# A change to a kernel

A Trainium2 kernel in raw Bass. Each change is traced through the code before it is run; then its result is given, and at the end why.

## The inputs

From the reference program:

~~~python
kernel_name = 'mk_decoder_postln_d1_seqx_r4_3c1b0a'
~~~

The reference program's inputs, by name, type and shape:

~~~text
x: float32 [16, 256, 256]
ctx_1024: float32 [16, 256, 256]
L0_attn_Wq: float32 [256, 256]
L0_attn_bq: float32 [256]
L0_attn_Wk: float32 [256, 256]
L0_attn_bk: float32 [256]
L0_attn_Wv: float32 [256, 256]
L0_attn_bv: float32 [256]
L0_attn_Wo: float32 [256, 256]
L0_attn_bo: float32 [256]
L0_xattn_in_proj_w: float32 [768, 256]
L0_xattn_in_proj_b: float32 [768]
L0_xattn_out_proj_w: float32 [256, 256]
L0_xattn_out_proj_b: float32 [256]
L0_ffn_router_weight: float32 [32, 256]
L0_ffn_router_bias: float32 [32]
L0_ffn_gate_w: float32 [32, 128, 256]
L0_ffn_up_w: float32 [32, 128, 256]
L0_ffn_down_w: float32 [32, 256, 128]
L0_ffn_shared_gate_w: float32 [256, 256]
L0_ffn_shared_up_w: float32 [256, 256]
L0_ffn_shared_down_w: float32 [256, 256]
~~~

## The kernel

This version passes the check below. Parts that the changes do not touch are left out, as marked.

~~~python
import numpy as np
import concourse.bass as bass
from concourse import mybir
from contextlib import ExitStack
import functools
P = 128
D = 256
DK = D // P
S = 256
T = S // P
H, HD = 16, 16
CH = 64
NP = H // 2
E, EI = 32, 128
GRP, GE = 4, E // 4
TOPK, TOPG = 4, 2
# ... lines 17 to 23 left out
YS = 4
FT = 2
STEPS = 12
QR = P // 4
VW = 2 * 2 * HD
SEMAPHORES = (
    "a_gb", "a_hbT", "a_hg", "a_norm", "a_num", "a_pTb", "a_pr", "a_prT", "a_q", "a_row", "a_sc", "a_sha", "a_shb", "a_tanh",
    "a_v", "a_vo", "a_x1", "a_x1T", "a_x2", "a_x2T", "a_xbT", "a_z", "g_frs", "g_iota", "g_pow1", "g_pow2", "g_rs1",
    "g_rs2", "g_xc", "g_xc2", "ld_cT", "ld_const", "ld_hs", "ld_qk", "ld_vo", "ld_w", "ld_wq", "ld_we", "ld_x", "ld_xT",
    "p_av1", "p_av2", "p_den", "p_down", "p_gu", "p_hbT", "p_k", "p_out2", "p_pTa", "p_pTb", "p_prT", "p_q", "p_rank",
    "p_router", "p_s1", "p_s2", "p_setup", "p_sg", "p_spread", "p_su", "p_sum", "p_tab", "p_vo", "p_x1T", "p_x2T",
    "p_xbT", "p_z", "st_hs", "st_zrow", "v_adr", "v_fve", "v_h1", "v_hb", "v_hb1", "v_hs", "v_key", "v_msel",
    "v_mx", "v_mxa", "v_mxb", "v_nblk", "v_nmr", "v_o", "v_onehot", "v_own", "v_place", "v_r", "v_rden", "v_rep", "v_route",
    "v_setup", "v_sha", "v_shb", "v_sum", "v_tab", "v_ve1", "v_ve2", "v_yb", "v_zrow",
    *(f"{n}{u}" for n in ("ld_f", "st_out") for u in range(STEPS)),
    *(f"{n}{u}" for n in ("st_rowa", "st_rowb") for u in range(2)),
    *(f"ld_row{u}" for u in range(ROWS)), *(f"st_y{u}" for u in range(YS)))
def quarters(rows, full):
    tails = range(E + 1)
# ... lines 43 to 55 left out
def shapes(nseq):
    n = nseq * S
    full = n * TOPK // P
    groups = -(-quarters(n * TOPK, full) // 8) * 2
# ... lines 60 to 67 left out
def constants(nseq):
# ... lines 69 to 88 left out
    at, out = 0, {}
# ... lines 90 to 94 left out
def build(nc, d, out):
    F32, I32 = mybir.dt.float32, mybir.dt.int32
    ALU, ACT, AX = mybir.AluOpType, mybir.ActivationFunctionType, mybir.AxisListType
    nseq = d["x"].shape[0]
    N, REGION, FULL, GROUPS = shapes(nseq)
    CC, _ = constants(nseq)
    TABLE = CC["number"][1]
# ... lines 102 to 108 left out
    with ctx:
# ... lines 110 to 114 left out
        bank = [banks[:, b, :] for b in range(8)]
        const = sb("const", [P, sum(w for _, w in CC.values())])
        def c(name, rows=P):
            at, w = CC[name]
            return const[0:rows, at:at + w]
# ... lines 120 to 124 left out
        w_shared_in = w_early[:, DK * 4 * D:].rearrange("p (k n) -> p k n", k=DK)
        w_mix = w_early[:, :].rearrange("p (q n) -> p q n", q=4)
        w_router = sb("w_router", [P, DK, E])
        bias_router = sb("bias_router", [P, E])
        w_shared_out = sb("w_shared_out", [P, DK, D])
        w_expert = sb("w_expert", [P, E, 3 * D])
# ... lines 131 to 144 left out
        nblk = sb("nblk", [E, 2])
# ... lines 146 to 150 left out
        macc = sb("macc", [P, T, E])
# ... lines 152 to 201 left out
        x2 = [sa(f"x2{u}", [P, T, D]) for u in range(2)]
        x2T = [sa(f"x2T{u}", [P, DK, S]) for u in range(2)]
        hs = [sa(f"hs{u}", [P, DK, S]) for u in range(2)]
        row = [sa(f"row{u}", [P, TOPK, T, RW]) for u in range(2)]
        sc = sa("sc", [P, T, E])
# ... lines 207 to 217 left out
        msel = sa("msel", [P, T, E])
# ... lines 219 to 233 left out
        past = sb("past", [E, TABLE])
        tab = sb("tab", [1, 4, TABLE])
# ... lines 236 to 256 left out
        SEM = {name: sem(name) for name in SEMAPHORES}
        def after(e, semaphore, value):
            if value > 0:
                e.wait_ge(semaphore, value)
# ... lines 261 to 267 left out
        def values(engine, row, n):
            _, v = nc.values_load_multi_w_load_instructions(
                tab_i[0:1, row, n:n + UNROLL], engines=[engine], min_val=0,
                max_val=(E * REGION - (P if n < FULL else QR), (E - 1) * 3 * D)[row],
                skip_runtime_bounds_check_because="the table is clamped to the experts and their regions for any counts")
            return {n + u: v[u] for u in range(UNROLL)}
        def quarter(g):
            return range(FULL + 4 * g, FULL + 4 * g + 4)
# ... lines 276 to 281 stand in the diff
            return e.transpose(o, i, ident)
        def pe_setup(e):
            e.wait_ge(SEM["v_zrow"], 1)
            for _ in range(5):
                e.matmul(bank[7][:, 0:D], zrow[:, 0:P], zrow[:, 0:D], start=True, stop=True)
            e.wait_ge(SEM["ld_qk"], 16 * 2)
# ... lines 288 to 300 left out
            e.wait_ge(SEM["ld_vo"], 16)
# ... lines 302 to 306 left out
        def pe_setup_out(e):
            e.wait_ge(SEM["ld_const"], 16 * 5)
# ... lines 309 to 314 left out
        def pe_z(e, i):
            e.wait_ge(SEM["ld_xT"], 16 * (i + 1))
# ... lines 317 to 321 left out
            m.then_inc(SEM["p_z"], 1)
# ... lines 323 to 361 left out
        def pe_v(e, i):
            e.wait_ge(SEM["ld_cT"], 16 * (i + 1))
# ... lines 364 to 378 left out
        def pe_scores2(e, i):
            e.wait_ge(SEM["a_q"], i + 1)
            after(e, SEM["v_ve1"], min(i + 2, nseq))
            for t in range(T):
                for hf in range(DK):
                    for a in range(2):
                        for j in range(4):
                            ch, rows = 2 * t + a, slice(32 * j, 32 * j + 32)
                            at = (t * DK + hf) * 2 * CH
# ... lines 388 to 418 left out
        def pe_av2(e, i):
# ... lines 420 to 422 left out
            for t in range(T):
                for g in range(DK):
                    for a in range(2):
                        at = slice(g * S + t * P + a * CH, g * S + t * P + (a + 1) * CH)
                        for j in range(4):
                            m = e.matmul(bank[6][32 * j:32 * j + 32, at], vM[i % 2][:, t, 4 * g + j, a * 2 * HD:(a + 1) * 2 * HD],
                                         own[t][:, 4 * g + j, a * CH:(a + 1) * CH], start=True, stop=True)
            m.then_inc(SEM["p_av2"], 1)
        def pe_spread(e, i):
            e.wait_ge(SEM["v_rden"], i + 1)
            for t in range(T):
                for a in range(2):
                    for g in range(DK):
                        at = slice(g * S + t * P + a * CH, g * S + t * P + (a + 1) * CH)
                        for j in range(4):
                            dims = (2 * t + a) * D + g * P + 32 * j
                            m = e.matmul(bank[3][32 * j:32 * j + 32, at], c("spread")[:, dims:dims + 32], rden[:, :],
# ... lines 440 to 446 left out
                                 start=k == 0, stop=k == DK - 1)
            m.then_inc(SEM["p_out2"], 1)
        def pe_x2T(e, i):
            e.wait_ge(SEM["a_x2"], i + 1)
# ... lines 451 to 464 stand in the diff
            after(e, SEM["a_vo"], min(i + 5, nseq))
# ... lines 466 to 480 stand in the diff
            e.wait_ge(SEM["v_msel"], i + 1)
            f = lambda a: a[:, :, :].rearrange("p t x -> p (t x)")
# ... lines 483 to 493 stand in the diff
            e.wait_ge(SEM["v_nblk"], 1)
            e.matmul(bank[7][0:E, 1:3], c("upto", E), nblk[:, :], start=True, stop=True).then_inc(SEM["p_tab"], 1)
# ... lines 496 to 504 stand in the diff
            for q in range(4):
                m = e.matmul(bank[7][q * QR:(q + 1) * QR, FULL:FULL + GROUPS], c("ones", 1)[:, 0:QR],
                             tab[:, 3, FULL + q:TABLE:4], start=True, stop=True)
            m.then_inc(SEM["p_tab"], 1)
        def pe_xbT(e, s):
# ... lines 510 to 512 left out
            m.then_inc(SEM["p_xbT"], 1)
        def pe_gu(e, s):
# ... lines 515 to 521 left out
            if kind == "Q":
                e.wait_ge(SEM["ld_wq"], 64 * (g + 1))
            for k in range(DK if kind == "Q" else 0):
                for q in range(4):
                    at = k * P + q * QR
# ... lines 527 to 529 left out
        def pe_hbT(e, s):
            e.wait_ge(SEM["v_hb"], s + 1)
            transpose(e, bank[2 + s % 4][:, 2 * EI:2 * EI + P], hb[s % 4][:, :]).then_inc(SEM["p_hbT"], 1)
        def pe_down(e, s, w):
            kind, g = SLOTS[s]
            o = bank[6 + s % 2]
            if kind == "F":
                e.wait_ge(SEM["v_hb"], s + 1)
# ... lines 538 to 558 left out
        def pe_out(e):
# ... lines 560 to 566 left out
            e.wait_ge(SEM["ld_hs"], 16 * nseq)
# ... lines 568 to 582 left out
        def vec_out(e, ch):
            def sums(g):
# ... lines 585 to 588 left out
                e.tensor_tensor(part(g, 3), sum_rows(g), part(g, 3), ALU.add).then_inc(SEM["v_sum"], 1)
# ... lines 590 to 596 left out
                e.tensor_scalar(fve[u][:, 0:n], fag[u][:, 0:n, 1], TOPK * TOPK * LN_EPS, None, ALU.add).then_inc(SEM["v_fve"], 1)
# ... lines 598 to 607 left out
        def pool_out(e):
            for g, (j, n) in enumerate(OUTS):
                u = g % STEPS
                e.wait_ge(SEM["v_fve"], g + 1)
                e.tensor_tensor(frs[u][:, 0:n], fve[u][:, 0:n], fhalf[:, 0:n], ALU.pow).then_inc(SEM["g_frs"], 1)
        def act_out(e):
            for g, (j, n) in enumerate(OUTS):
                u = g % STEPS
                e.wait_ge(SEM["v_nmr"], g + 1)
                for t in range(n):
                    m = e.activation(f4[u][:, t, 0, :], f4[u][:, t, 3, :], ACT.Identity, scale=frs[u][:, t:t + 1],
# ... lines 619 to 622 left out
                    .then_inc(SEM[f"st_out{u}"], 16)
            for u in range(STEPS):
                e.wait_ge(SEM[f"st_out{u}"], 16 * ((len(OUTS) - 1 - u) // STEPS + 1))
        @blk.tensor
# ... lines 627 to 633 stand in the diff
                    pe_x2T(e, t - 4)
                if live(t):
                    pe_z(e, t)
                if live(t - 4):
                    pe_router(e, t - 4)
# ... lines 639 to 646 left out
                if live(t - 5):
                    pe_up(e, t - 5)
                if live(t - 2):
                    pe_pTa(e, t - 2)
                if live(t - 4):
                    pe_gate(e, t - 4)
# ... lines 653 to 671 left out
                    pe_spread(e, t - 2)
                if live(t - 1):
                    pe_q(e, t - 1)
                if live(t - 4):
# ... lines 676 to 684 stand in the diff
            pe_gu(e, 0)
            pe_xbT(e, 2)
            pe_gu(e, 1)
            for s in range(BLOCKS):
# ... lines 689 to 699 left out
        def copy(e, o, i, done):
            e.activation(o, i, ACT.Copy).then_inc(SEM[done], 1)
        def act_z(e, i):
            e.wait_ge(SEM["p_z"], i + 1)
            for k in range(DK):
                m = e.activation(zT[:, k, :], bank[5][:, k * S:(k + 1) * S], ACT.Identity, bias=g_bias[:, k, 0:1])
# ... lines 706 to 714 left out
        def act_v(e, i):
            for t in range(T):
                for hh in range(2):
                    for a in range(2):
                        rows = slice((a ^ hh) * CH, ((a ^ hh) + 1) * CH)
                        at = (2 * a + hh) * HD
# ... lines 721 to 723 left out
            m.then_inc(SEM["a_v"], 1)
# ... lines 725 to 730 left out
        def act_tanh(e, i):
            e.wait_ge(SEM["p_s1"], i + 1)
            for t in range(T):
                e.activation(t12[:, 0, t, :], bank[5][:, t * S:(t + 1) * S], ACT.Tanh, scale=0.5, bias=r_half[i % 2][:, t:t + 1])
                m = e.activation(t12[:, 1, t, :], bank[5][:, t * S:(t + 1) * S], ACT.Tanh, bias=r_sb[i % 2][:, t:t + 1])
            m.then_inc(SEM["a_tanh"], 1)
        def act_pr(e, i):
            e.wait_ge(SEM["v_mx"], i + 1)
            for t in range(T):
                m = e.activation(pr[:, t, :], t12[:, 0, t, :], ACT.Exp, scale=0.1, bias=nmx[:, t:t + 1],
                                 accum_out=den[i % 2][:, t:t + 1])
            m.then_inc(SEM["a_pr"], 1)
        def act_prT(e, i):
            e.wait_ge(SEM["p_prT"], i + 1)
            copy(e, prT[i % 2][:, :, :, :].rearrange("p a b c -> p (a b c)"), bank[5][:, :], "a_prT")
        def act_x1T(e, i):
            e.wait_ge(SEM["p_x1T"], i + 1)
# ... lines 748 to 754 stand in the diff
                m = e.activation(qT[:, k, :], bank[0][:, k * S:(k + 1) * S], ACT.Identity, bias=b_cross[:, k, 0:1])
            m.then_inc(SEM["a_q"], 1)
        def act_sha(e, i):
            e.wait_ge(SEM["v_sha"], i + 1)
            f = sha[:, :, :].rearrange("p j x -> p (j x)")
            e.activation(f, f, ACT.Exp, scale=HD ** -0.5).then_inc(SEM["a_sha"], 1)
        def act_shb(e, i):
            f = shb[:, :, :].rearrange("p j x -> p (j x)")
            e.activation(f, f, ACT.Exp, scale=HD ** -0.5).then_inc(SEM["a_shb"], 1)
# ... lines 764 to 770 left out
        def act_num(e, i):
            e.wait_ge(SEM["p_av2"], i + 1)
            copy(e, num[:, :, :].rearrange("p a b -> p (a b)"), bank[6][:, :], "a_num")
        def act_norm1(e, i):
            e.wait_ge(SEM["g_rs1"], i + 1)
            for t in range(T):
                m = e.activation(x1[i % 2][:, t, :], xc[:, t, :], ACT.Identity, scale=rs1[:, t:t + 1],
                                 bias=nmr1[:, t:t + 1])
            m.then_inc(SEM["a_x1"], 1)
        def act_row(e, i):
            after(e, SEM[f"st_rowa{i % 2}"], 16 * TOPK * (i // 2))
            after(e, SEM[f"st_rowb{i % 2}"], 16 * TOPK * (i // 2))
            e.activation(row[i % 2][:, :, :, 0:D],
                         x2[i % 2][:, :, :].rearrange("p (k t) d -> p k t d", k=1).to_broadcast([P, TOPK, T, D]), ACT.Copy)\
                .then_inc(SEM["a_row"], 1)
        def act_norm2(e, i):
            e.wait_ge(SEM["g_rs2"], i + 1)
            for t in range(T):
                m = e.activation(x2[i % 2][:, t, :], xc2[i % 2][:, t, :], ACT.Identity, scale=rs2[i % 2][:, t:t + 1],
                                 bias=nmr2[i % 2][:, t:t + 1])
# ... lines 791 to 802 stand in the diff
            copy(e, xbT[s % 2][:, :], bank[s % 2][:, 0:D], "a_xbT")
        def act_gb(e, s):
            e.wait_ge(SEM["p_gu"], s + 1)
            e.activation(gb[s % 4][:, :], bank[2 + s % 4][:, 0:EI], ACT.Tanh, scale=0.5).then_inc(SEM["a_gb"], 1)
        def act_hbT(e, s):
            g = SLOTS[s][1]
            e.wait_ge(SEM["p_hbT"], g + 1)
            copy(e, hbT[g % 2][:, :], bank[2 + s % 4][:, 2 * EI:2 * EI + P], "a_hbT")
        def act_wgu(e, s, w):
            kind, n = SLOTS[s]
            if kind == "F":
                if n % UNROLL == 0:
                    w.update(values(mybir.EngineType.Activation, 1, n))
                e.activation(wgu[s % WG][:, :], w_flat[:, bass.ds(w.pop(n), DK * D)], ACT.Copy)
        @blk.scalar
        def _(e):
# ... lines 819 to 825 stand in the diff
                    act_z(e, t)
                if live(t - 4):
                    act_sc(e, t - 4)
                if live(t - 1):
# ... lines 830 to 842 left out
                if live(t - 4):
                    act_gates(e, t - 4)
# ... lines 845 to 850 left out
                if live(t - 4):
                    act_row(e, t - 4)
# ... lines 853 to 855 left out
                    act_k(e, t)
                if live(t - 3):
                    act_norm2(e, t - 3)
                if live(t - 1):
# ... lines 860 to 865 stand in the diff
            act_wgu(e, 0, w)
            act_xbT(e, 0)
            act_wgu(e, 1, w)
            act_xbT(e, 1)
# ... lines 870 to 884 left out
        def vec_r(e, i, ch):
# ... lines 886 to 891 left out
            e.tensor_scalar(r_neg[i % 2][:, :], r_sb[i % 2][:, :], -1.0, None, ALU.mult).then_inc(SEM["v_r"], 1)
        def vec_th(e, i, ch):
# ... lines 894 to 902 left out
            e.tensor_tensor(nmx[:, :], mx[:, :], tenth_neg[:, :], ALU.mult).then_inc(SEM["v_mx"], 1)
        def stats(e, ch, stats, aggr, neg, ve, told, src):
# ... lines 905 to 911 left out
            e.tensor_scalar(ve[:, :], aggr[:, :, 1], LN_EPS, None, ALU.add).then_inc(SEM[told], 1)
        def vec_x1(e, i, ch):
            e.wait_ge(SEM["p_av1"], i + 1)
            e.wait_ge(SEM["g_xc"], i + 1)
# ... lines 916 to 943 left out
        def vec_o(e, i, ch):
# ... lines 945 to 947 left out
            e.tensor_tensor(f, bank[3][:, :], f, ALU.mult).then_inc(SEM["v_o"], 1)
        def vec_x2(e, i, ch):
            e.wait_ge(SEM["p_out2"], i + 1)
            e.wait_ge(SEM["g_xc2"], i + 1)
# ... lines 952 to 954 left out
        def vec_route(e, i, ch):
            e.wait_ge(SEM["a_sc"], i + 1)
            ch(e.tensor_scalar(sc[:, :, :], sc[:, :, :], 0.5, 0.5, ALU.mult, ALU.add))
            rb = bias_router[:, :].rearrange("p (a b) -> p a b", a=1).to_broadcast([P, T, E])
            ch(e.tensor_tensor(sfc[:, :, :], sc[:, :, :], rb, ALU.add))
            for t in range(T):
                for g in range(GRP):
                    m = e.max(g8[:, t, g, :], sfc[:, t, g * GE:(g + 1) * GE])
            ch(m)
            ch(e.tensor_tensor(gs[:, :, 0:GRP], g8[:, :, :, 0], g8[:, :, :, 1], ALU.add))
            for t in range(T):
                m = e.max(gm[:, t, :], gs[:, t, :])
            ch(m)
            ch(e.tensor_copy(gv[:, :, 0:TOPG], gm[:, :, 0:TOPG]))
            for t in range(T):
                m = e.match_replace(gr[:, t, :], gv[:, t, :], gs[:, t, :], BIG)
            ch(m)
            ch(e.tensor_scalar(gsel[:, :, :], gr[:, :, 0:GRP], BIG, None, ALU.is_ge))
            for t in range(T):
                m = e.tensor_tensor(tmp[:, t, 0:E].rearrange("p (a b) -> p a b", a=GRP),
                                    sfc[:, t, :].rearrange("p (a b) -> p a b", a=GRP),
                                    gsel[:, t, :].rearrange("p (a b) -> p a b", b=1).to_broadcast([P, GRP, GE]),
                                    ALU.mult)
            ch(m)
            ch(e.tensor_scalar(tmp[:, :, 0:E], tmp[:, :, 0:E], 0.0, None, ALU.add))
            for t in range(T):
                m = e.max(em[:, t, :], tmp[:, t, 0:E])
            ch(m)
            ch(e.tensor_copy(ev[:, :, 0:TOPK], em[:, :, 0:TOPK]))
            for t in range(T):
                m = e.match_replace(er[:, t, :], ev[:, t, :], tmp[:, t, :], BIG)
            m.then_inc(SEM["v_route"], 1)
        def vec_choice(e, i, ch):
            e.wait_ge(SEM["v_route"], i + 1)
            ch(e.tensor_scalar(msel[:, :, :], er[:, :, 0:E], BIG, None, ALU.is_ge))
            for t in range(1, T):
                ch(e.tensor_tensor(macc[:, t, :], macc[:, t - 1, :], msel[:, t - 1, :], ALU.add))
            ch(e.tensor_tensor(wraw[:, :, :], sc[:, :, :], msel[:, :, :], ALU.mult))
            ch(e.tensor_reduce(wsum[:, :], wraw[:, :, :], AX.X, ALU.add))
            ch(e.tensor_scalar(wsum[:, :], wsum[:, :], 1e-20, None, ALU.add))
            ch(e.reciprocal(wsum[:, :], wsum[:, :]))
            for t in range(T):
                m = e.tensor_scalar(wraw[:, t, :], wraw[:, t, :], wsum[:, t:t + 1], 0.5 * TOPK * ROUTE_SCALE,
                                    ALU.mult, ALU.mult)
            m.then_inc(SEM["v_msel"], 1)
# ... lines 1000 to 1010 stand in the diff
            start = c("region").rearrange("p (a b) -> p a b", a=1).to_broadcast([P, T, E])
            ch(e.tensor_tensor(key[:, :, :], rank, start, ALU.add))
            ch(e.tensor_tensor(macc[:, 0, :], macc[:, T - 1, :], msel[:, T - 1, :], ALU.add))
            ch(e.tensor_tensor(key[:, :, :], key[:, :, :], msel[:, :, :], ALU.mult))
            for t in range(T):
                m = e.max(slot[:, t, :], key[:, t, :])
            ch(m)
            ch(e.tensor_tensor(mine[:, :, :, :],
                               key[:, :, :].rearrange("p t (k x) -> p t k x", k=1).to_broadcast([P, T, TOPK, E]),
                               slot[:, :, 0:TOPK].rearrange("p t (k x) -> p t k x", x=1).to_broadcast([P, T, TOPK, E]),
                               ALU.is_equal))
            ch(e.tensor_tensor(mine[:, :, :, :], mine[:, :, :, :],
                               wraw[:, :, :].rearrange("p t (k x) -> p t k x", k=1).to_broadcast([P, T, TOPK, E]),
                               ALU.mult))
            after(e, SEM[f"st_rowa{i % 2}"], 16 * TOPK * (i // 2))
            after(e, SEM[f"st_rowb{i % 2}"], 16 * TOPK * (i // 2))
            e.wait_ge(SEM["a_row"], i + 1)
            e.tensor_scalar(idx[i % 2][:, :, :], slot[:, :, 0:TOPK], -1.0, None, ALU.add)
            e.tensor_scalar(row[i % 2][:, :, :, D + 1].bitcast(I32), row[i % 2][:, :, :, D + 1].bitcast(I32),
                            float(2 * T * TOPK), None,
                            ALU.add)
            e.tensor_reduce(row[i % 2][:, :, :, D].rearrange("p k t -> p t k"), mine[:, :, :, :], AX.X, ALU.add)\
                .then_inc(SEM["v_key"], 1)
        def vec_tables(e, ch):
# ... lines 1035 to 1037 left out
            e.wait_ge(SEM["p_tab"], 1)
            ch(e.tensor_copy(counts[:, :], bank[7][0:E, 0:1]))
            ch(e.tensor_scalar(cnt_i[:, :], c("round", E), counts[:, 0:1], None, ALU.add))
# ... lines 1041 to 1043 left out
            ch(e.scalar_tensor_tensor(over[:, :], place[:, E:E + 1], -4.0, place[:, E + 2:E + 3], ALU.mult, ALU.add))
            ch(e.scalar_tensor_tensor(order[:, :], over[:, :], 64.0, c("minus", E), ALU.mult, ALU.add))
            e.tensor_scalar(place[:, 0:E], ident[0:E, 0:E], order[:, 0:1], None, ALU.mult).then_inc(SEM["v_place"], 1)
            e.tensor_scalar(rows_full[:, :], place[:, E:E + 1], float(P), None, ALU.mult)
            e.wait_ge(SEM["p_tab"], 2)
            ch(e.tensor_scalar(above[:, :], bank[7][0:E, 8:8 + E], order[:, 0:1], None, ALU.is_gt))
            ch(e.tensor_reduce(rank[:, :], above[:, :], AX.X, ALU.add))
            ch(e.tensor_tensor(rank[:, :], bank[7][0:E, 8 + E:9 + E], rank[:, :], ALU.add))
            ch(e.scalar_tensor_tensor(nblk[:, 1:2], rank[:, :], float(FULL), over[:, :], ALU.is_ge, ALU.mult))
            ch(e.tensor_scalar(some[:, :], nblk[:, 1:2], 1.0, None, ALU.min))
            e.tensor_tensor(nblk[:, 0:1], place[:, E + 1:E + 2], some[:, :], ALU.subtract).then_inc(SEM["v_nblk"], 1)
            e.wait_ge(SEM["p_tab"], 3)
            ch(e.tensor_copy(upto[:, :], bank[7][0:E, 1:3]))
            e.tensor_tensor(start[:, :], upto[:, :], nblk[:, :], ALU.subtract)
            e.tensor_scalar(past[:, full], c("number", E)[:, full], upto[:, 0:1], None, ALU.is_ge)
            ch(e.tensor_scalar(past[:, tails], c("number", E)[:, tails], upto[:, 1:2], None, ALU.is_ge))
            e.scalar_tensor_tensor(onehot[:, full], c("number", E)[:, full], start[:, 0:1], past[:, full],
# ... lines 1061 to 1069 stand in the diff
            e.tensor_tensor(tab[:, 3, :], tab[:, 0, :], tab[:, 2, :], ALU.subtract)
            ch(e.tensor_tensor(tab[:, 0, :], tab[:, 0, :], tab[:, 2, :], ALU.min))
            ch(e.scalar_tensor_tensor(tab[:, 0, :], tab[:, 1, :], float(REGION), tab[:, 0, :], ALU.mult, ALU.add))
            e.tensor_scalar(tab_i[:, 0, :], tab[:, 0, :], float(P), None, ALU.add).then_inc(SEM["v_adr"], 1)
            e.tensor_scalar(tab_i[:, 1, :], tab[:, 1, :], float(3 * D), None, ALU.mult).then_inc(SEM["v_tab"], 1)
            e.wait_ge(SEM["p_tab"], 5)
            e.scalar_tensor_tensor(away[:, full], bank[7][:, full], c("part")[:, 0:1], c("nowhere")[:, full],
                                   ALU.is_gt, ALU.mult)
            ch(e.scalar_tensor_tensor(away[:, FULL:], bank[7][:, FULL:FULL + GROUPS], c("part32")[:, 0:1],
                                      c("nowhere")[:, FULL:], ALU.is_gt, ALU.mult))
        def vec_hb(e, s):
            e.wait_ge(SEM["a_gb"], s + 1)
            e.scalar_tensor_tensor(hb1[s % 2][:, :], gb[s % 4][:, :], 1.0, bank[2 + s % 4][:, 0:EI],
                                   ALU.add, ALU.mult).then_inc(SEM["v_hb1"], 1)
            e.wait_ge(SEM["v_hb1"], s + 1)
            e.tensor_tensor(hb[s % 4][:, :], hb1[s % 2][:, :], bank[2 + s % 4][:, EI:2 * EI], ALU.mult)\
                .then_inc(SEM["v_hb"], 1)
        def vec_idx(e, s):
            kind, n = SLOTS[s]
            at = n if kind == "F" else FULL + n
            e.wait_ge(SEM[f"ld_row{s % ROWS}"], loads(s))
            e.tensor_tensor(idcol[s % ROWS][:, :], rowsb[s % ROWS][:, D + 1:RW].bitcast(I32), away[:, at:at + 1],
                            ALU.max)
        def vec_yb(e, s):
            e.wait_ge(SEM["p_down"], s + 1)
            after(e, SEM[f"st_y{s % YS}"], 16 * (s // YS))
            e.scalar_tensor_tensor(yb[s % YS][:, :], bank[6 + s % 2][:, 0:D], rowsb[s % ROWS][:, D:D + 1],
                                   rowsb[s % ROWS][:, 0:D], ALU.mult, ALU.add).then_inc(SEM["v_yb"], 1)
        @blk.vector
        def _(e):
# ... lines 1100 to 1110 left out
            ch(e.memset(macc[:, :, :], 0.0))
            e.wait_ge(SEM["ld_qk"], 16 * 2)
            for k in range(DK):
                for j, b in enumerate((b_attn[:, k, 0:1], b_attn[:, k, 2:3], b_attn[:, k, 3:4])):
                    m = e.tensor_scalar(rep[:, k, j, :], zrow[:, 0:P], b, None, ALU.add)
# ... lines 1116 to 1120 left out
            for db in range(DK):
                e.tensor_copy(g_vo[:, db, D:D + 1], bank[4 * db][:, D:D + 1])
            e.wait_ge(SEM["p_setup"], 2)
            e.tensor_copy(g_bias[:, :, 0], bank[1][:, 0:DK]).then_inc(SEM["v_setup"], 1)
# ... lines 1125 to 1131 stand in the diff
                    vec_sha(e, t - 2, ch)
                if live(t - 2):
                    vec_mxb(e, t - 2, ch)
                if live(t):
# ... lines 1136 to 1138 left out
                if t == 0:
                    e.wait_ge(SEM["g_iota"], 1)
                    for u in range(2):
                        m = e.tensor_scalar(row[u][:, :, :, D + 1].bitcast(I32), dest_id[:, :, :], float(u * T * TOPK), None,
                                            ALU.add)
                    ch(m)
                    e.wait_ge(SEM["ld_const"], 16 * 5)
                    for k in range(DK):
                        for hh in range(2):
                            m = e.tensor_scalar(bk_masked[:, k, hh:hh + 1], c("headmask")[:, hh:hh + 1],
                                                b_cross[:, k, 1:2], None, ALU.mult)
# ... lines 1150 to 1155 left out
                if live(t - 4):
                    vec_route(e, t - 4, ch)
                if live(t - 4):
                    vec_hs1(e, t - 4, ch)
                if live(t - 4):
                    vec_choice(e, t - 4, ch)
# ... lines 1162 to 1166 left out
                    vec_o(e, t - 2, ch)
                if live(t - 5):
                    vec_hs2(e, t - 5, ch)
                if live(t - 4):
# ... lines 1171 to 1176 stand in the diff
            vec_hb(e, 0)
            for s in range(BLOCKS):
                if s + 1 < BLOCKS:
                    vec_hb(e, s + 1)
# ... lines 1181 to 1184 left out
        def pool_xc(e, i):
            e.wait_ge(SEM["ld_x"], 16 * (i + 1))
            after(e, SEM["a_x1"], i)
            for t in range(T):
                m = e.tensor_tensor(xc[:, t, :], x_sb[:, t, :], c_out[:, 0, :], ALU.add)
            m.then_inc(SEM["g_xc"], 1)
        def pool_rs1(e, i):
# ... lines 1192 to 1194 left out
            e.tensor_tensor(nmr1[:, :], neg1[:, :], rs1[:, :], ALU.mult).then_inc(SEM["g_rs1"], 1)
        def pool_rs2(e, i):
# ... lines 1197 to 1199 left out
            e.tensor_tensor(nmr2[i % 2][:, :], neg2[i % 2][:, :], rs2[i % 2][:, :], ALU.mult).then_inc(SEM["g_rs2"], 1)
        def pool_xc2(e, i):
            for t in range(T):
                m = e.tensor_tensor(xc2[i % 2][:, t, :], x1[i % 2][:, t, :], c_out[:, 1, :], ALU.add)
            m.then_inc(SEM["g_xc2"], 1)
        def pool_scattera(e, i):
            e.wait_ge(SEM["v_key"], i + 1)
# ... lines 1207 to 1216 left out
        def _(e):
            e.iota(dest_id[:, :, :], [[1, TOPK], [TOPK, T]], base=-2 * T * TOPK,
                   channel_multiplier=TILES * TOPK).then_inc(SEM["g_iota"], 1)
# ... lines 1220 to 1233 left out
            for n in range(BLOCKS):
                e.wait_ge(SEM["v_yb"], n + 1)
                e.indirect_dma_start(y, bass.IndirectOffsetOnAxis(ap=idcol[n % ROWS][:, :], axis=0), yb[n % YS][:, :],
# ... lines 1237 to 1239 left out
        def _(e):
            def load_xT(e, i):
                after(e, SEM["p_s1"], i)
                e.dma_start(xT[:, :, :], d["xT"][bass.ds(i, 1), :, :].rearrange("a p (k s) -> p (a k) s", k=DK))\
                    .then_inc(SEM["ld_xT"], 16)
            def load_x(e, i):
                after(e, SEM["g_xc"], i)
                e.dma_start(x_sb[:, :, :], d["x"][bass.ds(i, 1), :, :].rearrange("a (t p) d -> p (a t) d", p=P))\
                    .then_inc(SEM["ld_x"], 16)
            def load_c(e, i):
                after(e, SEM["p_k"], i)
                e.dma_start(cT[:, :, :, :, :].rearrange("p k t a s -> p (k t a s)"),
                            d["ctxT"][bass.ds(i, 1), :, :].rearrange("a p s -> p (a s)"))\
                    .then_inc(SEM["ld_cT"], 16)
            def store_hs(e, i):
                e.wait_ge(SEM["v_hs"], i + 1)
                e.dma_start(inner[:, i * DK * S:(i + 1) * DK * S], hs[i % 2][:, :, :].rearrange("p k s -> p (k s)"))\
                    .then_inc(SEM["st_hs"], 16)
            def load_rest(e, i):
                if i == nseq - LATE:
                    e.wait_ge(SEM["p_s2"], nseq)
                e.dma_start(w_flat[:, bass.ds(i * SHARE, SHARE)],
                            d["w_expert"].rearrange("p e n -> p (e n)")[:, bass.ds(i * SHARE, SHARE)])\
                    .then_inc(SEM["ld_we"], 16)
            def store_zero(e, i):
                part = E // nseq
                e.dma_start(routed.rearrange("(e r) w -> r e w", e=E)[0:P, i * part:(i + 1) * part, :],
                            zrow[:, :].rearrange("p (e w) -> p e w", e=1).to_broadcast([P, part, RW]))\
                    .then_inc(SEM["st_zrow"], 16)
            e.dma_start(wa[:, :, 0:2 * D + 1], d["w_attn"][:, :, 0:2 * D + 1]).then_inc(SEM["ld_qk"], 16)
            e.dma_start(b_attn[:, :, :], d["b_attn"]).then_inc(SEM["ld_qk"], 16)
            load_xT(e, 0)
            e.dma_start(wa[:, :, 2 * D + 1:], d["w_attn"][:, :, 2 * D + 1:]).then_inc(SEM["ld_vo"], 16)
            e.dma_start(const[:, :], d["const"]).then_inc(SEM["ld_const"], 16)
            e.dma_start(b_cross[:, :, :], d["b_cross"]).then_inc(SEM["ld_const"], 16)
            e.dma_start(bo_rows[:, :, :], d["bo_rows"]).then_inc(SEM["ld_const"], 16)
            e.dma_start(w_cross[:, :, :, :], d["w_cross"]).then_inc(SEM["ld_const"], 16)
            e.dma_start(bias_router[:, :], d["bias_router"]).then_inc(SEM["ld_const"], 16)
            load_c(e, 0)
            load_x(e, 0)
            e.dma_start(w_router[:, :, :], d["w_router"]).then_inc(SEM["ld_w"], 16)
            e.dma_start(w_shared_in[:, :, :], d["w_shared_in"]).then_inc(SEM["ld_w"], 16)
            e.dma_start(w_shared_out[:, :, :], d["w_shared_out"]).then_inc(SEM["ld_w"], 16)
# ... lines 1283 to 1297 left out
            e.wait_ge(SEM["v_adr"], 1)
            e.wait_ge(SEM["st_zrow"], 16 * nseq)
            for u in range(2):
                e.wait_ge(SEM[f"st_rowa{u}"], 16 * TOPK * nseq // 2)
            for u in range(2):
                e.wait_ge(SEM[f"st_rowb{u}"], 16 * TOPK * nseq // 2)
            def load_wq(g, q):
                if q == 0 and g == 0:
                    e.wait_ge(SEM["v_tab"], 1)
                if q == 0 and g % 2 == 0:
                    wanted.update(values(mybir.EngineType.SP, 1, FULL + 4 * g))
# ... lines 1309 to 1315 stand in the diff
            at, wanted = {}, {}
            for s, (kind, n) in enumerate(SLOTS):
                if kind == "F" and n % UNROLL == 0:
                    at.update(values(mybir.EngineType.SP, 0, n))
                if kind == "Q" and n % 2 == 0:
                    at.update(values(mybir.EngineType.SP, 0, FULL + 4 * n))
                if s >= ROWS:
                    e.wait_ge(SEM[f"st_y{s % YS}"], 16 * ((s - ROWS) // YS + 1))
                if kind == "F":
                    e.dma_start(rowsb[s % ROWS][:, :], routed[bass.ds(at.pop(n), P), :])\
                        .then_inc(SEM[f"ld_row{s % ROWS}"], 16)
                else:
                    for q, a in enumerate(quarter(n)):
                        e.dma_start(rowsb[s % ROWS][q * QR:(q + 1) * QR, :], routed[bass.ds(at.pop(a), QR), :])\
                            .then_inc(SEM[f"ld_row{s % ROWS}"], 16)
                for q in range(4):
                    if s > q and SLOTS[s - 1 - q][0] == "Q":
                        load_wq(SLOTS[s - 1 - q][1], q)
                if s == ROWS:
                    e.wait_ge(SEM["st_hs"], 16 * nseq)
                if s >= ROWS and (s - ROWS) % 6 == 0 and live((s - ROWS) // 6):
                    load_hs((s - ROWS) // 6)
            sync_out(e)
_SHARED = ("w_attn", "b_attn", "b_cross", "bo_rows", "w_cross", "bias_router", "w_router", "w_shared_in",
           "w_shared_out", "w_expert")
def layouts(i):
    f = lambda n: np.asarray(i[n])
    rows = lambda w: w.reshape(DK, P, *w.shape[1:]).swapaxes(0, 1)
    x, ctx = f("x"), f("ctx_1024")
    cols = lambda a: a.transpose(0, 2, 1).reshape(-1, DK, P, S).transpose(0, 2, 1, 3).reshape(-1, P, DK * S)
# ... lines 1346 to 1379 left out
~~~

## The check

Each version is built for the chip and then run in the instruction-level simulator with its race detector on. The run must end, and the outputs must be finite and agree with the reference within bounds. A version can fail by a data race, a semaphore race, a deadlock, NaN or inf, wrong values, a read of memory that it has not written, or a refusal by the build. The simulator fills memory that was never written with NaN and refuses most reads of bytes that still belong to an earlier tile.

## Change 1, to the kernel above

~~~diff
--- before.py
+++ after.py
@@ -276,6 +276,7 @@
         def loads(s):
             return sum(64 if SLOTS[a][0] == "Q" else 16 for a in range(s % ROWS, s + 1, ROWS))
         blk = ctx.enter_context(nc.Block())
+        LAST = nseq - 1
         def live(i):
             return 0 <= i < nseq
         def transpose(e, o, i):
@@ -451,14 +452,15 @@
             after(e, SEM["v_hs"], i - 1)
             for k in range(DK):
                 for t in range(T):
-                    m = transpose(e, bank[7][:, k * S + t * P:k * S + (t + 1) * P], x2[i % 2][:, t, k * P:(k + 1) * P])
+                    m = transpose(e, bank[0 if i == LAST else 7][:, k * S + t * P:k * S + (t + 1) * P],
+                                  x2[i % 2][:, t, k * P:(k + 1) * P])
             m.then_inc(SEM["p_x2T"], 1)
         def pe_router(e, i):
             e.wait_ge(SEM["a_x2T"], i + 1)
             e.wait_ge(SEM["ld_w"], 16 * 3)
             for t in range(T):
                 for k in range(DK):
-                    m = e.matmul(bank[7][:, t * E:(t + 1) * E], x2T[i % 2][:, k, t * P:(t + 1) * P], w_router[:, k, :],
+                    m = e.matmul(bank[1 if i == LAST else 7][:, t * E:(t + 1) * E], x2T[i % 2][:, k, t * P:(t + 1) * P], w_router[:, k, :],
                                  start=k == 0, stop=k == DK - 1)
             m.then_inc(SEM["p_router"], 1)
         def pe_gate(e, i):
@@ -466,15 +468,19 @@
             after(e, SEM["v_ve2"], min(i + 2, nseq))
             for b in range(DK):
                 for k in range(DK):
-                    m = e.matmul(bank[6][:, b * S:(b + 1) * S], w_shared_in[:, k, 0 * P + b * P:1 * P + b * P],
+                    m = e.matmul(bank[2 if i == LAST else 6][:, b * S:(b + 1) * S], w_shared_in[:, k, 0 * P + b * P:1 * P + b * P],
                                  x2T[i % 2][:, k, :], start=k == 0, stop=k == DK - 1)
             m.then_inc(SEM["p_sg"], 1)
         def pe_up(e, i):
-            after(e, SEM["a_sc"], min(i + 2, nseq))
-            after(e, SEM["v_hs"], i)
+            if i < LAST - 1:
+                e.wait_ge(SEM["a_sc"], i + 2)
+                after(e, SEM["v_hs"], i)
+            else:
+                e.wait_ge(SEM["a_v"], nseq)
+            o = bank[{LAST - 1: 3, LAST: 4}.get(i, 7)]
             for b in range(DK):
                 for k in range(DK):
-                    m = e.matmul(bank[7][:, b * S:(b + 1) * S], w_shared_in[:, k, 2 * P + b * P:3 * P + b * P],
+                    m = e.matmul(o[:, b * S:(b + 1) * S], w_shared_in[:, k, 2 * P + b * P:3 * P + b * P],
                                  x2T[i % 2][:, k, :], start=k == 0, stop=k == DK - 1)
             m.then_inc(SEM["p_su"], 1)
         def pe_rank(e, i):
@@ -483,11 +489,11 @@
             e.matmul(bank[5][:, 0:T * E], c("before"), f(msel), start=True, stop=False)
             m = e.matmul(bank[5][:, 0:T * E], c("ones"), f(macc), start=False, stop=True)
             m.then_inc(SEM["p_rank"], 1)
+        def pe_counts(e):
+            e.matmul(bank[7][0:E, 0:1], macc[:, T - 1, :], c("ones")[:, 0:1], start=True, stop=False)
+            e.matmul(bank[7][0:E, 0:1], msel[:, T - 1, :], c("ones")[:, 0:1], start=False, stop=True)\
+                .then_inc(SEM["p_tab"], 1)
         def pe_tables(e):
-            e.wait_ge(SEM["v_key"], nseq)
-            e.wait_ge(SEM["v_hs"], nseq)
-            e.matmul(bank[7][0:E, 0:1], macc[:, 0, :], c("ones")[:, 0:1], start=True, stop=True)\
-                .then_inc(SEM["p_tab"], 1)
             e.wait_ge(SEM["v_place"], 1)
             e.matmul(bank[7][0:E, 8:9 + E], c("ones", E)[:, 0:E], place[:, 0:E + 1], start=True, stop=True)\
                 .then_inc(SEM["p_tab"], 1)
@@ -496,9 +502,9 @@
             e.wait_ge(SEM["v_onehot"], 1)
             e.matmul(bank[5][0:1, 0:TABLE], counts[:, :], onehot[:, :], start=True, stop=True)
             e.matmul(bank[5][0:1, TABLE:2 * TABLE - FULL], rows_full[:, :], onehot[:, FULL:TABLE], start=True, stop=True)
-            e.matmul(bank[6][0:1, 0:TABLE], c("ones", E)[:, 0:1], past[:, :], start=True, stop=True)
-            e.matmul(bank[6][0:1, TABLE:TABLE + FULL], nblk[:, 0:1], past[:, 0:FULL], start=True, stop=True)
-            e.matmul(bank[6][0:1, TABLE + FULL:2 * TABLE], nblk[:, 1:2], past[:, FULL:TABLE], start=True, stop=True)\
+            e.matmul(bank[1][0:1, 0:TABLE], c("ones", E)[:, 0:1], past[:, :], start=True, stop=True)
+            e.matmul(bank[1][0:1, TABLE:TABLE + FULL], nblk[:, 0:1], past[:, 0:FULL], start=True, stop=True)
+            e.matmul(bank[1][0:1, TABLE + FULL:2 * TABLE], nblk[:, 1:2], past[:, FULL:TABLE], start=True, stop=True)\
                 .then_inc(SEM["p_tab"], 1)
             e.wait_ge(SEM["v_adr"], 1)
             e.matmul(bank[7][:, 0:FULL], c("ones", 1), tab[:, 3, 0:FULL], start=True, stop=True)
@@ -627,7 +633,7 @@
         def _(e):
             pe_setup(e)
             e.wait_ge(SEM["v_setup"], 1)
-            for t in range(nseq + 6):
+            for t in range(nseq + 2):
                 if live(t - 2):
                     pe_scores2(e, t - 2)
                 if live(t - 4):
@@ -676,9 +682,22 @@
                     pe_rank(e, t - 4)
                 if live(t - 2):
                     pe_out2(e, t - 2)
+            pe_x2T(e, LAST - 1)
+            pe_router(e, LAST - 1)
+            pe_up(e, LAST - 2)
+            pe_gate(e, LAST - 1)
+            pe_up(e, LAST - 1)
+            pe_x2T(e, LAST)
+            pe_rank(e, LAST - 1)
+            pe_router(e, LAST)
+            pe_gate(e, LAST)
+            pe_up(e, LAST)
+            pe_rank(e, LAST)
+            pe_counts(e)
             pe_tables(e)
             e.wait_ge(SEM["ld_we"], 16 * nseq)
             e.wait_ge(SEM["v_tab"], 1)
+            e.wait_ge(SEM["v_hs"], nseq)
             w = values(mybir.EngineType.PE, 1, 0)
             pe_xbT(e, 0)
             pe_xbT(e, 1)
@@ -748,7 +767,7 @@
             copy(e, x1T[:, :, :].rearrange("p a b -> p (a b)"), bank[0][:, :], "a_x1T")
         def act_x2T(e, i):
             e.wait_ge(SEM["p_x2T"], i + 1)
-            copy(e, x2T[i % 2][:, :, :].rearrange("p a b -> p (a b)"), bank[7][:, :], "a_x2T")
+            copy(e, x2T[i % 2][:, :, :].rearrange("p a b -> p (a b)"), bank[0 if i == LAST else 7][:, :], "a_x2T")
         def act_q(e, i):
             e.wait_ge(SEM["p_q"], i + 1)
             for k in range(DK):
@@ -791,12 +810,15 @@
             m.then_inc(SEM["a_x2"], 1)
         def act_sc(e, i):
             e.wait_ge(SEM["p_router"], i + 1)
-            e.activation(sc[:, :, :].rearrange("p a b -> p (a b)"), bank[7][:, 0:T * E], ACT.Tanh, scale=0.5)\
+            if i == LAST:
+                e.wait_ge(SEM["v_msel"], LAST)
+            e.activation(sc[:, :, :].rearrange("p a b -> p (a b)"), bank[1 if i == LAST else 7][:, 0:T * E], ACT.Tanh,
+                         scale=0.5)\
                 .then_inc(SEM["a_sc"], 1)
         def act_gates(e, i):
             e.wait_ge(SEM["p_sg"], i + 1)
             after(e, SEM["st_hs"], 16 * (i - 1))
-            e.activation(hs[i % 2][:, :, :].rearrange("p a b -> p (a b)"), bank[6][:, :], ACT.Tanh, scale=0.5)\
+            e.activation(hs[i % 2][:, :, :].rearrange("p a b -> p (a b)"), bank[2 if i == LAST else 6][:, :], ACT.Tanh, scale=0.5)\
                 .then_inc(SEM["a_hg"], 1)
         def act_xbT(e, s):
             e.wait_ge(SEM["p_xbT"], s + 1)
@@ -819,7 +841,7 @@
             e.wait_ge(SEM["v_zrow"], 1)
             e.activation(t12[:, 0, 0, 0:1], zrow[:, 0:1], ACT.Tanh)
             e.wait_ge(SEM["v_setup"], 2)
-            for t in range(nseq + 6):
+            for t in range(nseq + 2):
                 if live(t - 4):
                     act_x2T(e, t - 4)
                 if live(t):
@@ -860,6 +882,15 @@
                     act_q(e, t - 1)
                 if live(t):
                     act_v(e, t)
+            act_x2T(e, LAST - 1)
+            act_sc(e, LAST - 1)
+            act_gates(e, LAST - 1)
+            act_row(e, LAST - 1)
+            act_norm2(e, LAST)
+            act_x2T(e, LAST)
+            act_sc(e, LAST)
+            act_gates(e, LAST)
+            act_row(e, LAST)
             e.wait_ge(SEM["v_tab"], 1)
             e.wait_ge(SEM["ld_we"], 16 * nseq)
             w = {}
@@ -1000,11 +1031,11 @@
         def vec_hs1(e, i, ch):
             e.wait_ge(SEM["a_hg"], i + 1)
             f = hs[i % 2][:, :, :].rearrange("p a b -> p (a b)")
-            e.scalar_tensor_tensor(f, f, 1.0, bank[6][:, :], ALU.add, ALU.mult).then_inc(SEM["v_h1"], 1)
+            e.scalar_tensor_tensor(f, f, 1.0, bank[2 if i == LAST else 6][:, :], ALU.add, ALU.mult).then_inc(SEM["v_h1"], 1)
         def vec_hs2(e, i, ch):
             e.wait_ge(SEM["p_su"], i + 1)
             f = hs[i % 2][:, :, :].rearrange("p a b -> p (a b)")
-            e.scalar_tensor_tensor(f, f, 0.5 * TOPK, bank[7][:, :], ALU.mult, ALU.mult).then_inc(SEM["v_hs"], 1)
+            e.scalar_tensor_tensor(f, f, 0.5 * TOPK, bank[{LAST - 1: 3, LAST: 4}.get(i, 7)][:, :], ALU.mult, ALU.mult).then_inc(SEM["v_hs"], 1)
         def vec_key(e, i, ch):
             e.wait_ge(SEM["p_rank"], i + 1)
             rank = bank[5][:, 0:T * E].rearrange("p (a b) -> p a b", a=T)
@@ -1061,9 +1092,12 @@
                                    ALU.is_ge, ALU.subtract)
             e.scalar_tensor_tensor(onehot[:, tails], c("number", E)[:, tails], start[:, 1:2], past[:, tails],
                                    ALU.is_ge, ALU.subtract).then_inc(SEM["v_onehot"], 1)
+            vec_hs2(e, LAST - 1, ch)
+            vec_hs1(e, LAST, ch)
+            vec_hs2(e, LAST, ch)
             e.wait_ge(SEM["p_tab"], 4)
-            e.tensor_scalar(tab[:, 1, :], bank[6][0:1, 0:TABLE], float(E - 1), None, ALU.min)
-            ch(e.tensor_tensor(tab[:, 0, :], c("number", 1), bank[6][0:1, TABLE:2 * TABLE], ALU.subtract))
+            e.tensor_scalar(tab[:, 1, :], bank[1][0:1, 0:TABLE], float(E - 1), None, ALU.min)
+            ch(e.tensor_tensor(tab[:, 0, :], c("number", 1), bank[1][0:1, TABLE:2 * TABLE], ALU.subtract))
             e.tensor_tensor(tab[:, 2, :], bank[5][0:1, 0:TABLE], step[:, :], ALU.subtract)
             ch(e.tensor_tensor(tab[:, 0, :], tab[:, 0, :], step[:, :], ALU.mult))
             ch(e.tensor_tensor(tab[:, 0, tails], bank[5][0:1, TABLE:2 * TABLE - FULL], tab[:, 0, tails], ALU.add))
@@ -1125,7 +1159,7 @@
             e.wait_ge(SEM["p_setup"], 3)
             e.tensor_copy(g_vo[:, :, 0:D], bank[3][:, :].rearrange("p (a b) -> p a b", a=DK))
             e.tensor_copy(c_bqbk[:, :], bank[2][:, 0:1]).then_inc(SEM["v_setup"], 1)
-            for t in range(nseq + 6):
+            for t in range(nseq + 2):
                 if live(t - 2):
                     vec_mxa(e, t - 2, ch)
                 if live(t - 2):
@@ -1171,6 +1205,14 @@
                     vec_key(e, t - 4, ch)
                 if live(t - 2):
                     vec_x2(e, t - 2, ch)
+            vec_route(e, LAST - 1, ch)
+            vec_choice(e, LAST - 1, ch)
+            vec_hs2(e, LAST - 2, ch)
+            vec_key(e, LAST - 1, ch)
+            vec_route(e, LAST, ch)
+            vec_choice(e, LAST, ch)
+            vec_hs1(e, LAST - 1, ch)
+            vec_key(e, LAST, ch)
             vec_tables(e, ch)
             for s in range(2):
                 vec_idx(e, s)
@@ -1309,7 +1351,8 @@
                 if q == 0 and g > 0:
                     e.wait_ge(SEM["p_down"], SLOTS.index(("Q", g - 1)) + 1)
                 at = wanted.pop(FULL + 4 * g + q)
-                e.dma_start(w_mix[:, q, :], d["w_expert"].rearrange("p e n -> p (e n)")[:, bass.ds(at, 3 * D)])                    .then_inc(SEM["ld_wq"], 16)
+                e.dma_start(w_mix[:, q, :], d["w_expert"].rearrange("p e n -> p (e n)")[:, bass.ds(at, 3 * D)])\
+                    .then_inc(SEM["ld_wq"], 16)
             def load_hs(i):
                 e.dma_start(hs_sb[:, i, :, :].rearrange("p k s -> p (k s)"), inner[:, i * DK * S:(i + 1) * DK * S])\
                     .then_inc(SEM["ld_hs"], 16)
~~~

### Trace

**Step 1. Hunks in order.**
- `LAST = nseq - 1` is added.
- `pe_x2T`: bank 0 for LAST. `pe_router`: bank 1 for LAST. `pe_gate`: bank 2 for LAST.
- `pe_up`: bank 3 for LAST-1 and bank 4 for LAST. For those two the waits become `a_v >= nseq`.
- `pe_counts` is new. It sums `macc[:, T-1]` and `msel[:, T-1]` into bank 7, column 0. The `v_key` and `v_hs` waits leave `pe_tables`.
- Table matmuls move from bank 6 to bank 1.
- PE loop shrinks to `nseq + 2`, with an explicit tail and `v_hs >= nseq` before the expert phase.
- ACT: matching banks, `act_sc(LAST)` waits `v_msel >= LAST`, shorter loop, tail.
- DVE: matching banks in `vec_hs1` and `vec_hs2`. Three hs calls sit inside `vec_tables`. Shorter loop, tail.
- `load_wq`: a line break only.

**Step 2. Are all indices covered?** The last trip is t = nseq+1. Then t-2 = LAST, t-3 = LAST-1, t-4 = LAST-2 and t-5 = LAST-3. The PE tail supplies x2T, router, gate and rank for LAST-1 and LAST, and up for LAST-2, LAST-1 and LAST. ACT supplies x2T, sc, gates and row for the last two, and norm2(LAST). DVE supplies route, choice and key for the last two, hs1 for LAST-1 and LAST, and hs2 for LAST-2 through LAST. Each index occurs once.

**Step 3. Banks in the tail.**
- x2T(LAST-1), bank 7: `after(v_hs, i - 1)` asks for LAST-2, which is hs2(LAST-3) on the last trip. It has drained the bank.
- up(LAST-2), bank 7: it waits `a_sc >= LAST`, so act_sc(LAST-1) has read the router result.
- gate(LAST-1), bank 6: it waits `v_ve2 >= nseq`, the end of vec_x2(LAST), the last printed DVE call of the loop. hs1(LAST-2) stands before it.
- up(LAST-1), bank 3: router(LAST-1) waited for act_x2T(LAST-1), which is after the whole ACT loop, and gate(LAST-1) waited for vec_x2(LAST). Both readers' loop work is over.
- x2T(LAST), bank 0: `a_x2 >= nseq` comes from act_norm2(LAST), also after the ACT loop. Banks 1, 2 and 4 follow on PE, so they are free as well.
- rank(LAST-1), bank 5: `v_msel >= LAST`, and choice(LAST-1) follows key(LAST-2). rank(LAST): choice(LAST) follows key(LAST-1).

No unguarded bank reuse appears here.

**Step 4. Is the count right and stable?** `macc[:, 0, :]` after key(LAST) equals `macc[:, T-1] + msel[:, T-1]`, the very sum pe_counts accumulates with start=True, then start=False. rank(LAST) has already waited `v_msel >= nseq`. key(LAST) writes only `macc[:, 0, :]`, which pe_counts does not read. Bank 7 was last read by hs2(LAST-2), before choice(LAST) on DVE. The values and the order hold.

**Step 5. Table banks.** Bank 1 is written after `v_onehot`. DVE reaches that after route(LAST), which waited `a_sc >= nseq`, so ACT has read router(LAST). Bank 5 is written after `v_onehot` too, and key(LAST) stands before it. DVE reads bank 1 after `p_tab >= 4`.

**Step 6. SBUF reuse across engines.** act_sc(LAST) overwrites `sc`; `v_msel >= LAST` covers choice(LAST-1)'s read. act_x2T(LAST) overwrites `x2T[LAST % 2]`, whose last reader up(LAST-2) is issued on PE before x2T(LAST). The Trainium skill's TensorE page says matmuls complete in program order. gates(LAST) overwrites `hs[LAST % 2]` after `st_hs >= 16*(LAST-1)`, meaning store_hs(LAST-2). `w_mix` overlaps `w_shared_in`, but load_wq waits `v_tab`, and `v_tab` follows hs2(LAST), which waited `p_su >= nseq`.

**Step 7. Deadlock?** DVE choice(LAST) needs act_sc(LAST), then router(LAST), then x2T(LAST), then hs2(LAST-2) and norm2(LAST). hs2(LAST-2) stands earlier on DVE. key(LAST-1) needs rank(LAST-1), which PE now issues after x2T(LAST), so it depends on `g_rs2 >= nseq`. Whether Pool puts scattera(LAST-1) before pool_rs2(LAST) stands in left-out lines 1220 to 1233, so that cycle stays undecided. act_row(LAST) needs only the scatter of LAST-2, whose key was in the loop. hs1(LAST) inside the tables needs gates(LAST), which ACT runs before row(LAST). No cycle shows in print.

**Step 8. New neighbours on DVE.** The inserted lines are:

`vec_hs2(e, LAST - 1, ch)`, `vec_hs1(e, LAST, ch)`, `vec_hs2(e, LAST, ch)`.

hs1(LAST) waits `a_hg >= nseq` and writes `f`, all of `hs[LAST % 2]`, with `.then_inc(SEM["v_h1"], 1)`. hs2(LAST) waits `p_su >= nseq`, then reads the same `f` and overwrites it. Is anything between them a wait for hs1's completion? The bodies are printed whole. `ch` is passed in but used in neither, and no `v_h1` wait appears. `p_su` reaches nseq from pe_up(LAST) on PE, whose waits are `a_v >= nseq` and PE order. pe_up(LAST) does not depend on hs1(LAST), so the wait can already be satisfied when hs1 starts.

How did the old loop order this pair? hs1(t-4) was followed by vec_choice(t-4), full of `ch(...)` steps, and hs2 came a whole trip later. Those chained steps stood between write and read. hs1(LAST-1) still has key(LAST) and the table chain before its hs2. Only the pair for LAST is adjacent.

Is queue order on DVE enough? The Trainium skill's VectorE page says the drain does not make a same-engine read-after-write safe: with no semaphore between two consecutive ops, a tail of the just-written tile was read stale. The kernel itself agrees: vec_hb waits `v_hb1` between two adjacent operations on `hb1`, and vec_choice waits `v_route` before reading `er`. So the read of `hs[LAST % 2]` is unordered with the write just before it, on every schedule.

**Step 9. Remaining places.** The expert phase on PE waits `v_hs >= nseq`, so banks 2, 4 and 6 are free for gu and down. ACT and SP wait `v_tab` or `v_adr`, both after hs2(LAST). Whether the table buffers share bytes with the loop buffers lies in left-out allocation lines.

**Step 10. Weighing.** The bank moves, the counts and the cross-engine waits hold. The unordered pair in step 8 is certain on any schedule and is what a race detector looks for. Pool order and arena overlap are only possible faults in unseen lines. The forecast is a data race on `hs[LAST % 2]` between `vec_hs1(LAST)` and `vec_hs2(LAST)`.

Verdict before the run: it fails with a data race (chance of passing: 6 in 100).

### Result

The version failed with a semaphore race.

~~~text
SemaphoreRace: SP (I-14176) increments semaphore 167:st_hs from 208 to 224 and is not ordered after Activation (I-7446)'s wait for it >= 208, which can be met by SP (I-14173) (incremented it to 208) and also by this update: on hardware the wait may pass after either.
~~~

## Trying a fix

`store_hs(13)` takes `st_hs` from 208 to 224. The Activation wait for 208 is `16 * (i - 1)` with i = 14, so it stands in `act_gates(14)`, likely LAST - 1 of 16. In the loop `vec_hs1(i + 1)` waited `a_hg` before `vec_hs2(i)` released `store_hs(i)`. The new vector tail puts `vec_hs2(e, LAST - 2, ch)` before `vec_hs1(e, LAST - 1, ch)`, and `vec_tables` repeats this with `vec_hs2(e, LAST - 1, ch)` before `vec_hs1(e, LAST, ch)`. Stores on one queue do not complete in order. A repair can order each store after the gate wait or after earlier stores; `store_hs` does the latter for both pairs and keeps the new tail. Step 8's missing `v_h1` wait is mended too.

~~~diff
--- before.py
+++ after.py
@@ -1095,4 +1095,5 @@
             vec_hs2(e, LAST - 1, ch)
             vec_hs1(e, LAST, ch)
+            e.wait_ge(SEM["v_h1"], nseq)
             vec_hs2(e, LAST, ch)
             e.wait_ge(SEM["p_tab"], 4)
@@ -1295,4 +1296,5 @@
                     .then_inc(SEM["ld_cT"], 16)
             def store_hs(e, i):
+                after(e, SEM["st_hs"], 16 * i)
                 e.wait_ge(SEM["v_hs"], i + 1)
                 e.dma_start(inner[:, i * DK * S:(i + 1) * DK * S], hs[i % 2][:, :, :].rearrange("p k s -> p (k s)"))\
~~~

Each store now starts only after all earlier stores have landed, so no uncounted increment can help meet a gate wait for 208 or 224. The wait names stores already issued, provided the left-out calls run in index order, so it should not deadlock. `v_h1` reaches nseq with `vec_hs1(LAST)`, just before the new vector wait, which orders the read of `hs`. The remaining risk is another lost ordering in the tail or overlap in left-out allocations. Chance of passing: 77 in 100.

The patched version passed the check.

The run confirms that both semaphore orders satisfy the detector; it was not repeated on a chip. It tested the hunks only together, so the `v_h1` line is not shown to be needed. The new `after` line cures the fault but adds more order than needed: each store after the first waits for all earlier ones, which gives up their overlap and holds SP's later work. That the stores are issued in index order was a guess at left-out lines. The try also treated both pairs as needing repair, but only the first did. `vec_key(e, LAST, ch)` waits `a_row >= nseq` before `vec_tables`, and ACT runs `act_gates(e, LAST)` before `act_row(e, LAST)`. So `store_hs(LAST - 1)` was already ordered after the gate wait for 224.

## Why change 1 failed

For a wait for at least a count, an increment it does not count is safe when ordered after the wait or after the increments counted; in the tail `store_hs(LAST - 2)` had neither against the wait in `act_gates(LAST - 1)`. In the passing kernel the first order held, through `a_hg` and DVE order.

A chip could be harmed (not run). The DMA page of the Trainium skill says two DMAs in flight on one semaphore can fill each other's count, so the activation could overwrite `hs[0]` while store 12 still reads it.

The trace in hindsight. Step 6 stopped short. Its reading "`st_hs >= 16*(LAST-1)`, meaning store_hs(LAST-2)" holds for LAST, because the `a_row` wait in key(LAST) keeps the next store behind that gate wait. But it never asked whether a later store could add to the same semaphore before a gate wait passed, and it looked only at LAST, while the message fits LAST-1.

The printed code showed it: `store_hs` waited only for `v_hs`, and the DVE tail has hs2(LAST-2) ahead of hs1(LAST-1). Step 2 checked that each call occurs once, and no step compared the old order of hs1 and hs2 with the new one for the sake of SP.

Step 8's pair is unordered by the VectorE page's rule, yet it was not what the run reported. The patched version adds `e.wait_ge(SEM["v_h1"], nseq)` there; whether the detector would flag the pair without it was not run. Step 10's statement that the cross-engine waits hold was false for the `st_hs` wait in `act_gates(LAST - 1)`.

To carry over. When a pipelined loop's tail is reordered, check each DMA semaphore wait below the final count: the next DMA's increment must still be ordered after that wait, through whichever engine releases the DMA, or after the increments that the wait counts.
